# A change to a kernel

A Trainium2 kernel in raw Bass. Each change is traced through the code before it is run; then its result is given, and at the end why.

## The inputs

The reference program's inputs, by name, type and shape:

~~~text
x: float32 [16, 256, 128]
ctx_1024: float32 [16, 64, 128]
mask_BxSxS2_bf1: bool [16, 256, 64]
mask_BxS2_bf1: bool [16, 64]
L0_xattn_Wq: float32 [128, 128]
L0_xattn_Wkv: float32 [128, 256]
L0_xattn_Wo: float32 [128, 128]
L0_ffn_w_gate: float32 [384, 128]
L0_ffn_w_up: float32 [384, 128]
L0_ffn_w_down: float32 [128, 384]
L1_xattn_Wq: float32 [128, 128]
L1_xattn_bq: float32 [128]
L1_xattn_Wk: float32 [128, 128]
L1_xattn_bk: float32 [128]
L1_xattn_Wv: float32 [128, 128]
L1_xattn_bv: float32 [128]
L1_xattn_Wo: float32 [128, 128]
L1_xattn_bo: float32 [128]
L1_ffn_expert_sel: float32 [16, 128]
L1_ffn_keys: float32 [16, 128, 32]
L1_ffn_values: float32 [16, 32, 128]
L1_ffn_route_scale: float32 [1]
L2_xattn_Wq: float32 [128, 128]
L2_xattn_bq: float32 [128]
L2_xattn_Wkv: float32 [128, 256]
L2_xattn_bkv: float32 [256]
L2_xattn_Wo: float32 [128, 128]
L2_xattn_bo: float32 [128]
L2_ffn_Wg: float32 [128, 512]
L2_ffn_bg: float32 [512]
L2_ffn_Wu: float32 [128, 512]
L2_ffn_bu: float32 [512]
L2_ffn_Wd: float32 [512, 128]
L2_ffn_bd: float32 [128]
L2_ffn_Wq: float32 [128, 512]
L2_ffn_keys: float32 [4, 64, 2, 64]
L2_ffn_down_embed: float32 [512, 128]
L2_ffn_up_embed: float32 [512, 128]
L3_xattn_wq_w: float32 [128, 128]
L3_xattn_wk_w: float32 [128, 128]
L3_xattn_wv_w: float32 [128, 128]
L3_xattn_dense_w: float32 [128, 128]
L3_xattn_wq_b: float32 [128]
L3_xattn_wk_b: float32 [128]
L3_xattn_wv_b: float32 [128]
L3_xattn_dense_b: float32 [128]
L3_ffn_gate_w: float32 [8, 128]
L3_ffn_gate_bias: float32 [8]
L3_ffn_w1: float32 [8, 128, 128]
L3_ffn_w3: float32 [8, 128, 128]
L3_ffn_w2: float32 [8, 128, 128]
L3_ffn_sw1: float32 [256, 128]
L3_ffn_sw3: float32 [256, 128]
L3_ffn_sw2: float32 [128, 256]
~~~

## The kernel

This version passes the check below. Parts that the changes do not touch are left out, as marked.

~~~python
from contextlib import ExitStack
import concourse.bass as bass
import numpy as np
from concourse import mybir
F32 = mybir.dt.float32
BF16 = mybir.dt.bfloat16
U8 = mybir.dt.uint8
I16 = mybir.dt.int16
U16 = mybir.dt.uint16
ALU = mybir.AluOpType
ACT = mybir.ActivationFunctionType
AX = mybir.AxisListType
ds = bass.ds
P = 128
B, SQ, SK, D = 16, 256, 64, 128
N_TILES = B * SQ // P
N_GROUPS = N_TILES // 4
GT = 4
GN = GT * P
# ... lines 20 to 28 left out
MOE1_E, MOE1_H, MOE1_K = 16, 32, 4
# ... lines 30 to 32 left out
E3 = 8
TOPK3 = 2
# ... lines 35 to 53 left out
def build(nc, dram):
    with ExitStack() as ctx:
# ... lines 56 to 58 left out
        def S(name):
            if name not in sems:
                sems[name] = ctx.enter_context(nc.semaphore(name))
            return sems[name]
        X = sb("X", [P, N_TILES, D])
        stats = sb("stats", [P, N_TILES, 6])
        W = {}
        pack_sb = {}
        big = sb("big", [P, 2 * N_GROUPS * NC0 * GN])
        HALF = N_GROUPS * NC0 * GN
# ... lines 69 to 88 left out
        gbias3 = sb("gbias3", [P, E3])
        rscale = sb("rscale", [P, 1])
        lnw = sb("lnw", [P, 10, N_TILES])
        hrow = sb("hrow", [P, 2, GN])
        hT = sb("hT", [P, 2, GN])
        qs = sb("qs", [P, 32])
        UP = big[:, 0:HALF].rearrange("p (g n) -> p g n", g=N_GROUPS)
        GATE = big[:, HALF:2 * HALF].rearrange("p (g n) -> p g n", g=N_GROUPS)
        class Carve:
            def __init__(self, limit=2 * HALF):
                self.at, self.limit = 0, limit
# ... lines 100 to 106 left out
        def bank(i):
            return psum[:, i, :]
        def tile_of(A, t):
            return A[:, ds(t, 1), :].rearrange("p a b -> p (a b)")
        def per_group(eng, body, first=0):
            with eng.Fori(0, N_GROUPS // 2 - 1) as k:
                for j in range(2):
                    body(2 * k + j, j, False)
            for g in (N_GROUPS - 2, N_GROUPS - 1):
                body(g, g % 2, g == N_GROUPS - 1)
        def groups2(eng, body):
            with eng.Fori(0, N_GROUPS // 2 - 1) as k:
                for j in range(2):
                    body(2 * k + j, j, True, True)
            body(N_GROUPS - 2, 0, True, False)
            body(N_GROUPS - 1, 1, False, False)
# ... lines 123 to 134 stand in the diff
        def at(s, name):
            return sum(count(x, name) for x in SUB[:SUB.index(s)])
        def settle(eng):
            eng.sem_inc(S("settled"), 1)
# ... lines 139 to 142 left out
                eng.wait_ge(chain, counter[0])
            return step
# ... lines 145 to 155 stand in the diff
            dve.tensor_tensor(diff, me, mo, ALU.subtract).then_inc(ln, 1)
            dve.scalar_tensor_tensor(out=var, in0=ve, scalar=D * LN_EPS, in1=vo, op0=ALU.add, op1=ALU.add).then_inc(ln, 1)
            dve.tensor_tensor(mn, me, mo, ALU.add).then_inc(ln, 1)
            dve.wait_ge(ln, n + 1)
            dve.scalar_tensor_tensor(out=sq, in0=diff, scalar=0.25, in1=diff, op0=ALU.mult, op1=ALU.mult).then_inc(ln, 1)
            dve.wait_ge(ln, n + 3)
            dve.tensor_scalar(mn, mn, 0.5, None, ALU.mult).then_inc(ln, 1)
# ... lines 163 to 168 stand in the diff
            dve.scalar_tensor_tensor(out=e, in0=e, scalar=-0.5, in1=var, op0=ALU.mult, op1=ALU.mult).then_inc(ln, 1)
            dve.wait_ge(ln, n + 7)
            dve.scalar_tensor_tensor(out=rs, in0=e, scalar=1.5, in1=y, op0=ALU.add, op1=ALU.mult).then_inc(ln, 1)
# ... lines 172 to 185 stand in the diff
                ins = dve.tensor_scalar(hrow[:, j, t * P:(t + 1) * P], tile_of(X, 4 * g + t),
                                        mean[:, ds(4 * g + t, 1)], rstd[:, ds(4 * g + t, 1)],
                                        ALU.subtract, ALU.mult)
            ins.then_inc(sem(s, "normed"), 1)
        def turn(pe, s, g, j, bank_free=None):
            pe.wait_ge(sem(s, "normed"), at(s, "normed") + g + 1)
            if bank_free is not None:
                pe.wait_ge(*bank_free)
            for t in range(GT):
                ins = pe.transpose(bank(0)[:, t * P:(t + 1) * P], hrow[:, j, t * P:(t + 1) * P], ident)
            ins.then_inc(sem(s, "turned"), 1)
        def take_turned(act, s, g, j):
            act.wait_ge(sem(s, "turned"), at(s, "turned") + g + 1 + 2)
            act.activation(hT[:, j, :], bank(0), ACT.Copy).then_inc(sem(s, "hT"), 1)
        def residual(dve, s, g, src, last_sub, ready):
            dve.wait_ge(*ready)
            if s in HAS_ROW:
                dve.wait_ge(sem(s, "biased"), at(s, "biased") + g + 1)
            xg = X[:, ds(4 * g, 4), :]
            dve.tensor_tensor(xg, xg, src.rearrange("p (t n) -> p t n", t=GT), ALU.add).then_inc(sem(s, "res"), 1)
            tail_stats(dve, s, g, last_sub)
        def tail_stats(dve, s, g, last_sub):
            if not last_sub:
                dve.wait_ge(sem(s, "res"), at(s, "res") + g + 1 + 1)
                for t in range(GT):
                    dve.bn_stats(tile_of(stats, 4 * g + t), tile_of(X, 4 * g + t)).then_inc(sem(s, "bn"), 1)
# ... lines 212 to 219 stand in the diff
            pool.wait_ge(S("rows"), 1)
            with pool.Fori(0, N_GROUPS) as g:
                pool.wait_ge(sem(s, "normed"), at(s, "normed") + g + 1)
                xg = X[:, ds(4 * g, 4), :]
                pool.tensor_tensor(xg, xg, row.unsqueeze(1).to_broadcast([P, GT, P]), ALU.add)\
                    .then_inc(sem(s, "biased"), 1)
# ... lines 226 to 245 left out
        class Heads:
            def __init__(self, s, scale, rope, keys):
                self.s, self.scale, self.rope, self.keys = s, scale, rope, keys
                self.ahead = 4 if rope else 3
                a = Carve()
                self.kbd = a.take(B * 256).rearrange("p (b n) -> p b n", b=B)
                self.kbd16 = a.take(B * 512, BF16).rearrange("p (b u n) -> p b u n", b=B, u=2)
                self.V2 = a.take(B * P).rearrange("p (b n) -> p b n", b=B)
                self.vw = [a.take(256) for _ in range(2)]
                self.pt = [a.take(2048) for _ in range(2)]
                self.qT = [a.take(256) for _ in range(self.ahead)]
                self.q16 = [a.take(256, BF16) for _ in range(2)]
                self.nm = [a.take(256) for _ in range(2)]
                self.nmT = [a.take(256, BF16) for _ in range(2)]
                self.oT = [a.take(256) for _ in range(2)]
                self.rz = a.take(256)
                if rope:
                    self.kT, self.t1, self.t2 = a.take(B * SK), a.take(512), a.take(512)
                    self.qe, self.qse = [a.take(256) for _ in range(2)], [a.take(256) for _ in range(2)]
                if keys:
                    self.km16, self.kmT = a.take(B * SK, BF16), a.take(B)
        heads = {
# ... lines 268 to 271 left out
        def query_taken(L, n):
            return (S("att_qe"), n) if L.rope else (hs("q16"), hat(L.s, "q16") + n)
        def heads_pool(pool, L):
            s = L.s
            pool.wait_ge(S("rows"), 1)
            pool.wait_ge(sem(s, "go"), at(s, "go") + 1)
# ... lines 278 to 281 left out
                pool.wait_ge(sem(s, "normed"), at(s, "normed") + g + 1)
                xg = X[:, ds(4 * g, 4), :]
                pool.tensor_tensor(xg, xg, row.unsqueeze(1).to_broadcast([P, GT, P]), ALU.add)\
                    .then_inc(sem(s, "biased"), 1)
# ... lines 286 to 317 left out
            else:
                for g in range(N_GROUPS):
# ... lines 320 to 326 stand in the diff
            pe.wait_ge(sem(s, "go"), at(s, "go") + 1)
            def K(i):
# ... lines 329 to 344 left out
                pe.wait_ge(sem(s, "hT"), at(s, "hT") + b // 2 + 1)
# ... lines 346 to 416 left out
                    pe.wait_ge(sem(s, "res"), at(s, "res") + b // 2 + 1)
# ... lines 418 to 445 left out
            for b in range(B + 2):
# ... lines 447 to 454 left out
                if b + L.ahead < B:
                    Q(b + L.ahead)
                if b + 2 < B:
# ... lines 458 to 467 stand in the diff
                act.activation(L.V2[:, 4 * i:4 * i + 4, :].rearrange("p b n -> p (b n)"), bank(5), ACT.Copy)\
                    .then_inc(hs("v"), 1)
            def keys16(i):
                act.wait_ge(hs("k"), hat(s, "k") + 4 * i + 4)
                act.activation(L.kbd16[:, 8 * i:8 * i + 8, 1, :], L.kbd[:, 8 * i:8 * i + 8, :], ACT.Copy,
                               scale=W["umask"][:, 1:2]).then_inc(hs("ka"), 1)
# ... lines 474 to 500 left out
            def exp(b, half):
# ... lines 502 to 504 left out
                act.activation(L.pt[b % 2][:, 1024 * half:1024 * half + 1024],
                               psum[:, 1 + 2 * half:3 + 2 * half, :].rearrange("p c n -> p (c n)"), ACT.Exp,
                               bias=L.kmT[:, b:b + 1] if L.keys else 0.0, scale=L.scale).then_inc(hs("pt"), 1)
            def norm_half(b):
# ... lines 509 to 512 left out
                    act.wait_ge(sem(s, "turned"), at(s, "turned") + g + 1)
                for t in (2, 3) if hf else (0, 1):
                    ins = act.activation(hrow[:, g % 2, t * P:(t + 1) * P], tile_of(X, 4 * g + t), ACT.Identity,
                                         scale=rstd[:, ds(4 * g + t, 1)], bias=shifted[:, ds(4 * g + t, 1)])
                if hf:
                    ins.then_inc(sem(s, "normed"), 1)
# ... lines 519 to 546 left out
            for b in range(B):
# ... lines 548 to 552 left out
                if b + L.ahead < B:
                    takeQ(b + L.ahead)
                if L.rope and b + 3 < B:
                    rotated16(b + 3)
# ... lines 557 to 564 stand in the diff
            def keys(i):
# ... lines 566 to 599 left out
            def res(g):
                residual(dve, s, g, bank(7), False, (hs("o_ps"), hat(s, "o_ps") + 2 * g + 2))
            normalise(dve, s, 0, 0)
            if L.keys:
                dve.wait_ge(S("ld_kmask"), 32)
                dve.tensor_scalar(L.km16, kmrow_u8[:, :], 1.0, MASKED, ALU.subtract, ALU.mult).then_inc(hs("mask"), 1)
                dve.tensor_scalar(L.kmT, kmT_u8[:, :], 1.0, MASKED, ALU.subtract, ALU.mult).then_inc(hs("mask"), 1)
# ... lines 607 to 613 left out
            for b in range(B + 2):
                if b + 2 < B:
                    mx(b + 2, 0)
                    mx(b + 2, 1)
                if b == 0:
# ... lines 619 to 628 stand in the diff
        vw0 = a0m.take(B * 130).rearrange("p (b h n) -> p b h n", b=B, h=2)
        m16 = a0m.take(N_TILES * P, BF16).rearrange("p (t n) -> p t n", t=N_TILES)
# ... lines 631 to 641 left out
            pe.sem_inc(sem(s, "turned"), 2)
# ... lines 643 to 653 left out
                turn(pe, s, g, g % 2, (sem(s, "hT"), at(s, "hT") + g) if g else None)
            def Q(g):
                pe.wait_ge(sem(s, "hT"), at(s, "hT") + g + 1)
# ... lines 657 to 707 left out
                    pe.wait_ge(sem(s, "res"), at(s, "res") + g + 1)
# ... lines 709 to 741 left out
        def att0_act(act):
            s = "a0"
            def keys(i):
                act.wait_ge(hs("k_ps"), i + 1)
                for h in range(2):
                    act.activation(kbd[:, 8 * i:8 * i + 8, h * SK:(h + 1) * SK],
                                   bank(3 + i).rearrange("p (b k) -> p b k", k=SK), ACT.Copy,
                                   scale=W["kmask64"][:, h:h + 1]).then_inc(hs("k"), 1)
# ... lines 750 to 796 left out
            dve.sem_inc(sem(s, "res"), 1)
# ... lines 798 to 820 left out
                    .then_inc(sem(s, "res"), 1)
# ... lines 822 to 835 left out
            dve.sem_inc(sem(s, "stats"), 1)
# ... lines 837 to 850 left out
            dve.sem_inc(sem(nxt, "go"), 1)
# ... lines 852 to 871 left out
                    pool.wait_ge(sem(s, "ln"), 2 * LN_STEPS)
                pool.wait_ge(sem(s, "turned"), at(s, "turned") + g + 1)
# ... lines 874 to 877 left out
                ins.then_inc(sem(s, "normed"), 1)
# ... lines 879 to 942 left out
        def f0_dve(dve):
# ... lines 944 to 950 left out
            bc = lambda a: a.unsqueeze(1).to_broadcast([P, 2, N_TILES])
# ... lines 952 to 966 left out
                dve.wait_ge(sem(s, "turned"), at(s, "turned") + g + 1)
                dve.tensor_copy(hrow[:, g % 2, :], xq[g % 2]).then_inc(sem(s, "normed"), 1)
# ... lines 969 to 1097 left out
        def f0_pe(pe):
# ... lines 1099 to 1101 left out
                    turn(pe, "f0", g + 1, 1 - g % 2, (sem("f0", "hT"), at("f0", "hT") + g + 1))
                pe.wait_ge(sem("f0", "hT"), at("f0", "hT") + g + 1)
# ... lines 1104 to 1112 left out
            for g in range(N_GROUPS):
                pe.wait_ge(S("f0_oq"), g + 1)
                if g >= 2:
                    pe.wait_ge(sem("f0", "res"), at("f0", "res") + g)
                for t in range(GT):
                    for c in range(NC0):
                        ins = pe.matmul(bank(7 - g % 2)[:, t * P:(t + 1) * P],
                                        prod_f[g % 2][:, c * GN + t * P:c * GN + (t + 1) * P],
# ... lines 1121 to 1144 stand in the diff
                def keys(t):
                    pe.wait_ge(S("f1_hid"), 4 * g + t + 1)
                    pe.matmul(bank(2 + t % 2), hT[:, j, t * P:(t + 1) * P], W["f1_keys"], start=True, stop=True)\
# ... lines 1148 to 1157 left out
                        pe.wait_ge(sem("f1", "res"), at("f1", "res") + g + 1)
# ... lines 1159 to 1174 left out
                tr(3)
                val(2)
# ... lines 1177 to 1190 stand in the diff
                for t in range(GT):
                    act.wait_ge(S("f1_tr"), 4 * g + t + 1)
                    if t >= 2:
# ... lines 1194 to 1228 stand in the diff
                if t >= 2:
                    dve.wait_ge(S("f1_tr"), 4 * g + t - 1)
# ... lines 1231 to 1234 left out
            def res(g):
                residual(dve, s, g, bank(7), False, (S("f1_val"), 4 * g + 4))
            def body(g, j):
                fixed = isinstance(g, int)
                hidden(g, 0)
                hidden(g, 1)
                if not (fixed and g == 0):
                    res(g - 1)
# ... lines 1243 to 1249 stand in the diff
            with dve.Fori(0, 2) as k:
                body(2 * k + 1, 1)
                body(2 * k + 2, 0)
            for g in range(5, N_GROUPS):
                body(g, g % 2)
# ... lines 1255 to 1260 stand in the diff
        ew_all = f2.take(GT * NH2 * 512)
        ew = [ew_all[:, t * NH2 * 512:(t + 1) * NH2 * 512] for t in range(GT)]
        ew_v = ew_all.rearrange("p (t n) -> p t n", t=GT)
        aT = f2.take(4 * 512).rearrange("p (c n) -> p c n", c=4)
# ... lines 1265 to 1283 left out
        def f2_pe(pe):
# ... lines 1285 to 1290 left out
                pe.wait_ge(sem(s, "hT"), at(s, "hT") + G + 1)
# ... lines 1292 to 1303 left out
                    pe.wait_ge(sem(s, "res"), at(s, "res") + g + 1)
# ... lines 1305 to 1309 left out
            def body(g, j, one_more, two_more):
# ... lines 1311 to 1354 left out
        def f2_act(act):
# ... lines 1356 to 1376 left out
            def exps(G, t):
# ... lines 1378 to 1380 left out
                for h in range(NH2):
                    if not (isinstance(G, int) and G == 0 and 4 * t + h < 2):
                        act.wait_ge(S("f2_mw"), 16 * G + 4 * t + h - 1)
                    act.activation(bank(EX_BANK + h % 2), ssum[t][:, h * 512:(h + 1) * 512], ACT.Exp,
                                   bias=shift2[:, t * NH2 + h:t * NH2 + h + 1]).then_inc(S("f2_ew"), 1)
            def norm(g, j):
                act.wait_ge(sem(s, "turned"), at(s, "turned") + g + 1)
                for t in range(GT):
                    ins = act.activation(hrow[:, j, t * P:(t + 1) * P], tile_of(X, 4 * g + t), ACT.Identity,
                                         scale=rstd[:, ds(4 * g + t, 1)], bias=shifted[:, ds(4 * g + t, 1)])
                ins.then_inc(sem(s, "normed"), 1)
# ... lines 1392 to 1400 left out
            def body(g, j, one_more, two_more):
                act.wait_ge(S("f2_pwT"), 4 * g + 1)
                for c in range(4):
                    act.wait_ge(S("f2_g_ps"), 4 * g + c + 1)
                    if c:
                        act.wait_ge(S("f2_aT"), 4 * g + c)
                    act.activation(sl[c % 2], bank(3), ACT.Silu, bias=col("f2_bg%d" % c)).then_inc(S("f2_sl"), 1)
                    act.wait_ge(S("f2_e_ps"), 4 * g + c + 1)
                    act.activation(sgT[:, c, :], bank(5), ACT.Silu).then_inc(S("f2_sg"), 1)
                    if c == 1 and two_more:
                        norm(g + 2, j)
                if one_more:
                    act.preload_act_table_set("natural_log_exp_and_others")
                if two_more:
                    take_turned(act, s, g + 2, j)
                if one_more:
                    logs(g + 1)
                    logz(g + 1)
                for t in range(GT):
                    if one_more:
                        exps(g + 1, t)
                    if two_more:
                        sims(g + 2, t, g + 1)
            groups2(act, body)
        def f2_pool(pool):
# ... lines 1426 to 1443 left out
            def bias(g):
                pool.wait_ge(sem(s, "normed"), at(s, "normed") + g + 1)
                xg = X[:, ds(4 * g, 4), :]
                pool.tensor_tensor(xg, xg, row.unsqueeze(1).to_broadcast([P, GT, P]), ALU.add)\
                    .then_inc(sem(s, "biased"), 1)
# ... lines 1449 to 1465 left out
        def f2_dve(dve):
# ... lines 1467 to 1529 left out
            def body(g, j, one_more, two_more):
                if one_more:
                    top(g + 1, 0)
                for c in range(4):
                    n = 4 * g + c
                    dve.wait_ge(S("f2_sl"), n + 1 + 1)
                    dve.wait_ge(S("f2_u_ps"), n + 1)
                    dve.scalar_tensor_tensor(out=aT[:, c, :], in0=bank(4 + 2 * (c % 2)),
                                             scalar=col("f2_bu%d" % c), in1=sl[c % 2],
                                             op0=ALU.add, op1=ALU.mult).then_inc(S("f2_aT"), 1)
                    if one_more:
                        best(g + 1, c)
                        if c < 3:
                            top(g + 1, c + 1)
                    if c == 1:
                        total(g)
                if one_more:
                    less_best(g + 1)
                    z(g + 1)
                    shift(g + 1)
                for t in range(GT):
                    dve.wait_ge(S("f2_tr"), 4 * g + t + 1)
                    dve.wait_ge(S("f2_sg"), 4 * g + 4 + 1)
                    if t >= 2:
                        dve.wait_ge(S("f2_o_ps"), 4 * g + t - 1)
                    dve.tensor_tensor(pwT[t % 2].rearrange("p (c n) -> p c n", c=4),
                                      bank(6 - 2 * (t % 2)).rearrange("p (c n) -> p c n", c=4),
                                      sgT[:, :, t * P:(t + 1) * P], ALU.mult).then_inc(S("f2_pwT"), 1)
                    if one_more:
                        weigh(g + 1, t)
                residual(dve, s, g, bank(7), False, (S("f2_o_ps"), 4 * g + 4))
            groups2(dve, body)
# ... lines 1562 to 1567 stand in the diff
        s3 = f3.take(GT * 4).rearrange("p (i t) -> p i t", i=4)
# ... lines 1569 to 1586 stand in the diff
                    pe.wait_ge(S("f3_sil"), n + 1)
                    pe.matmul(bank(1 + e % 2), W["f3_w1"][:, e * P:(e + 1) * P], hT[:, j, :], start=True, stop=True)\
                        .then_inc(S("f3_1_ps"), 1)
                    pe.wait_ge(S("f3_hid"), n + 1)
                    pe.matmul(bank(3 + e % 2), W["f3_w3"][:, e * P:(e + 1) * P], hT[:, j, :], start=True, stop=True)\
                        .then_inc(S("f3_3_ps"), 1)
# ... lines 1593 to 1598 stand in the diff
                    for t in range(GT):
# ... lines 1600 to 1607 left out
                for e in range(1, CH3):
                    up(e)
                    down(e - 1)
                    if e == 4 and not last:
                        turn(pe, s, g + 1, 1 - j, (sem("f3", "hT"), at("f3", "hT") + g + 1))
# ... lines 1613 to 1627 stand in the diff
                    act.wait_ge(S("f3_1_ps"), n + 1)
                    act.wait_ge(S("f3_hid"), n + 1)
                    act.activation(sil3[e % 2], bank(1 + e % 2), ACT.Silu).then_inc(S("f3_sil"), 1)
# ... lines 1631 to 1673 stand in the diff
                    dve.wait_ge(S("f3_sil"), n + 1 + 2)
# ... lines 1675 to 1678 left out
                def add(e):
                    n = CH3 * g + e
                    dve.wait_ge(S("f3_y_ps"), n + 1)
                    for t in range(GT):
                        xt = tile_of(X, 4 * g + t)
                        if e:
                            dve.wait_ge(S("f3_x"), 4 * (E3 * g + e - 1) + t + 1)
                        dve.scalar_tensor_tensor(out=xt, in0=bank(5 + e % 2)[:, t * P:(t + 1) * P],
                                                 scalar=gate3[:, t * E3 + e:t * E3 + e + 1], in1=xt,
                                                 op0=ALU.mult, op1=ALU.add).then_inc(S("f3_x"), 1)
                    dve.wait_ge(S("f3_x"), 4 * (E3 * g + e) + 4)
                    dve.sem_inc(S("f3_y"), 1)
                hid(0)
                for e in range(1, CH3):
                    hid(e)
# ... lines 1694 to 1700 stand in the diff
                xg = X[:, ds(4 * g, 4), :]
                dve.tensor_tensor(xg, xg, bank(5).rearrange("p (t n) -> p t n", t=GT), ALU.add)\
                    .then_inc(S("f3_y"), 1)
                dve.wait_ge(S("f3_y"), 9 * g + 9 + 2)
                dve.sem_inc(sem("f3", "res"), 1)
            groups2(dve, body)
        def setup_dve(dve):
            dve.wait_ge(S("ld_const"), 16)
            dve.memset(qs[:, 14:32], 0.0).then_inc(S("cst"), 1)
            dve.memset(qs[:, 13:14], ROUND).then_inc(S("cst"), 1)
# ... lines 1711 to 1715 left out
            dve.sem_inc(sem("a0", "stats"), 1)
# ... lines 1717 to 1722 left out
        def rows_finish_dve(dve):
# ... lines 1724 to 1731 left out
            dve.sem_inc(S("rows"), 1)
            dve.sem_inc(S("f2_simw"), 1)
        def rows_pe(pe):
# ... lines 1735 to 1740 left out
            for c in range(8):
# ... lines 1742 to 1747 stand in the diff
            x_in = dram["x"].rearrange("(t p) d -> p t d", p=P)
            sp.dma_start(X[:, 0:LN0, :], x_in[:, 0:LN0, :]).then_inc(S("ld_x"), 16)
            sp.dma_start(pack_sb["const"][:, :], dram["pack_const"]).then_inc(S("ld_const"), 16)
            sp.dma_start(pack_sb["a0"][:, :], dram["pack_a0"]).then_inc(S("ld_a0"), 16)
            sp.dma_start(ctx_sb[:, :, :].rearrange("p b k -> p (b k)"), dram["ctx"]).then_inc(S("ld_ctx"), 16)
            sp.dma_start(mask_u8[:, :], dram["mask"]).then_inc(S("ld_mask"), 16)
            sp.dma_start(X[:, LN0:N_TILES, :], x_in[:, LN0:N_TILES, :]).then_inc(S("ld_x"), 16)
            sp.dma_start(kmrow_u8[:, :], dram["kmrow"].to_broadcast([P, B * SK])).then_inc(S("ld_kmask"), 16)
            sp.dma_start(kmT_u8[:, :], dram["kmT"]).then_inc(S("ld_kmask"), 16)
            sp.dma_start(pack_sb["f0"][:, :], dram["pack_f0"]).then_inc(S("ld_f0"), 16)
            sp.dma_start(rows_bc[:, :], dram["rows"].to_broadcast([P, 4 * P])).then_inc(S("ld_rows"), 16)
            sp.dma_start(gbias3[:, :], dram["gbias"].to_broadcast([P, E3])).then_inc(S("ld_rows"), 16)
# ... lines 1760 to 1765 left out
            with sp.Fori(0, N_GROUPS) as g:
                sp.wait_ge(sem("f3", "res"), at("f3", "res") + g + 1 + 1)
                sp.dma_start(dram["out"].rearrange("(g t p) d -> p g t d", p=P, t=GT)[:, ds(g, 1)]
                             .rearrange("p a t d -> p (a t) d"), X[:, ds(4 * g, 4), :]).then_inc(S("stored"), 16)
            sp.wait_ge(S("stored"), 16 * N_GROUPS)
        @block.vector
        def _(dve):
            setup_dve(dve)
            for s, nxt in (("a0", "f0"), ("a1", "f1"), ("a2", "f2"), ("a3", "f3")):
                if s == "a0":
                    ln_finish_dve(dve, s)
# ... lines 1777 to 1784 stand in the diff
            act.wait_ge(S("cst"), 3)
            for s, nxt in (("a0", "f0"), ("a1", "f1"), ("a2", "f2"), ("a3", "f3")):
                if s == "a0":
                    ln_finish_act(act, s)
# ... lines 1789 to 1796 stand in the diff
            pe.wait_ge(S("cst"), 3)
            for s, nxt in (("a0", "f0"), ("a1", "f1"), ("a2", "f2"), ("a3", "f3")):
                if s == "a0":
                    att0_pe(pe)
# ... lines 1801 to 1807 stand in the diff
            pool.wait_ge(S("ld_const"), 16)
# ... lines 1809 to 1826 left out
    for n, L in (("q", SQ), ("k", SK)):
# ... lines 1828 to 1903 left out
~~~

## The check

Each version is built for the chip and then run in the instruction-level simulator with its race detector on. The run must end, and the outputs must be finite and agree with the reference within bounds. A version can fail by a data race, a semaphore race, a deadlock, NaN or inf, wrong values, a read of memory that it has not written, or a refusal by the build. The simulator fills memory that was never written with NaN and refuses most reads of bytes that still belong to an earlier tile.

## Change 1, to the kernel above

~~~diff
--- before.py
+++ after.py
@@ -123,12 +123,19 @@
         SUB = ("a0", "f0", "a1", "f1", "a2", "f2", "a3", "f3")
         HAS_ROW = {"a1": 0, "a2": 1, "a3": 2, "f2": 3}
         LN0 = 12
+        EARLY = 24
+        LN_PARTS = {"a0": ((0, LN0), (LN0, N_TILES)), "f1": ((0, EARLY), (EARLY, N_TILES)),
+                    "f3": ((0, EARLY), (EARLY, N_TILES))}
         LN_STEPS = 10
         ALL = dict(stats=1, ln=LN_STEPS, var=1, std=1, normed=N_GROUPS, turned=N_GROUPS, hT=N_GROUPS, biased=N_GROUPS,
                    res=N_GROUPS, bn=N_TILES, go=1)
+        def ln_parts(s):
+            return LN_PARTS.get(s, ((0, N_TILES),))
         def count(s, name):
+            if name in ("stats", "ln", "var", "std"):
+                return ALL[name] * len(ln_parts(s))
             if s == "a0":
-                return ALL[name] * (2 if name in ("stats", "ln", "var", "std") else 0 if name in ("biased", "go") else 1)
+                return 0 if name in ("biased", "go") else ALL[name]
             return 0 if (name == "biased" and s not in HAS_ROW) or (name == "go" and s[0] == "f") else ALL[name]
         def sem(s, name):
             return S(s + "_go" if name == "go" and s[0] == "f" else "all_" + name)
@@ -145,11 +152,11 @@
         mean, rstd, shifted, rlevel = lnw[:, 0, :], lnw[:, 1, :], lnw[:, 8, :], lnw[:, 9, :]
         ext_all = sb("ext", [P, 4, N_TILES])
         ext, normext = ext_all[:, 0:2, :], ext_all[:, 2:4, :]
-        def ln_finish_dve(dve, s, k=0):
-            lo, hi = ((0, LN0), (LN0, N_TILES))[k] if s == "a0" else (0, N_TILES)
+        def ln_var_dve(dve, s, k=0):
+            lo, hi = ln_parts(s)[k]
             me, mo, ve, vo = (stats[:, lo:hi, i] for i in (1, 4, 2, 5))
-            diff, sq, var, y, e = (lnw[:, i, lo:hi] for i in (2, 3, 4, 6, 7))
-            mn, rs, sh = (a[:, lo:hi] for a in (mean, rstd, shifted))
+            diff, sq, var = (lnw[:, i, lo:hi] for i in (2, 3, 4))
+            mn = mean[:, lo:hi]
             n = at(s, "ln") + k * LN_STEPS
             ln = sem(s, "ln")
             dve.wait_ge(sem(s, "stats"), at(s, "stats") + k + 1)
@@ -163,6 +170,12 @@
             dve.wait_ge(ln, n + 4)
             dve.scalar_tensor_tensor(out=var, in0=var, scalar=1.0 / D, in1=sq, op0=ALU.mult, op1=ALU.add)\
                 .then_inc(sem(s, "var"), 1)
+        def ln_rstd_dve(dve, s, k=0):
+            lo, hi = ln_parts(s)[k]
+            var, y, e = (lnw[:, i, lo:hi] for i in (4, 6, 7))
+            mn, rs, sh = (a[:, lo:hi] for a in (mean, rstd, shifted))
+            n = at(s, "ln") + k * LN_STEPS
+            ln = sem(s, "ln")
             dve.wait_ge(sem(s, "std"), at(s, "std") + k + 1)
             dve.tensor_tensor(e, y, y, ALU.mult).then_inc(ln, 1)
             dve.wait_ge(ln, n + 6)
@@ -172,14 +185,25 @@
             dve.wait_ge(ln, n + 8)
             dve.scalar_tensor_tensor(out=sh, in0=mn, scalar=-1.0, in1=rs, op0=ALU.mult, op1=ALU.mult).then_inc(ln, 2)
             dve.wait_ge(ln, n + LN_STEPS)
+        def ln_finish_dve(dve, s, k=0):
+            ln_var_dve(dve, s, k)
+            ln_rstd_dve(dve, s, k)
         def ln_finish_act(act, s, k=0):
-            lo, hi = ((0, LN0), (LN0, N_TILES))[k] if s == "a0" else (0, N_TILES)
+            lo, hi = ln_parts(s)[k]
             if s[0] == "a" and k == 0:
                 act.preload_act_table_set("natural_log_exp_and_others")
             act.wait_ge(sem(s, "var"), at(s, "var") + k + 1)
             act.activation(lnw[:, 5, lo:hi], lnw[:, 4, lo:hi], ACT.Ln).then_inc(S("all_lnv"), 1)
-            act.wait_ge(S("all_lnv"), SUB.index(s) + k + (s != "a0") + 1)
+            act.wait_ge(S("all_lnv"), at(s, "var") + k + 1)
             act.activation(lnw[:, 6, lo:hi], lnw[:, 5, lo:hi], ACT.Exp, scale=-0.5).then_inc(sem(s, "std"), 1)
+        def normalise_act(act, s, g, j, k=0):
+            act.wait_ge(sem(s, "ln"), at(s, "ln") + LN_STEPS * (k + 1))
+            act.wait_ge(sem(s, "normed"), at(s, "normed") + g)
+            act.wait_ge(sem(s, "turned"), at(s, "turned") + g + 1)
+            for t in range(GT):
+                ins = act.activation(hrow[:, j, t * P:(t + 1) * P], tile_of(X, 4 * g + t), ACT.Identity,
+                                     scale=rstd[:, ds(4 * g + t, 1)], bias=shifted[:, ds(4 * g + t, 1)])
+            ins.then_inc(sem(s, "normed"), 1)
         def normalise(dve, s, g, j):
             dve.wait_ge(sem(s, "turned"), at(s, "turned") + g + 1)
             for t in range(GT):
@@ -212,8 +236,8 @@
                 for i, op in enumerate((ALU.max, ALU.min) if s == "a0" else ()):
                     dve.tensor_reduce(ext[:, i, ds(4 * g, GT)], X[:, ds(4 * g, GT), :], AX.X, op)\
                         .then_inc(S("f0_ext"), 1)
-        def stats_done(dve, s, nxt):
-            dve.wait_ge(sem(s, "bn"), at(s, "bn") + N_TILES)
+        def stats_done(dve, s, nxt, k=0):
+            dve.wait_ge(sem(s, "bn"), at(s, "bn") + ln_parts(nxt)[k][1])
             dve.sem_inc(sem(nxt, "stats"), 1)
         def bias_rows(pool, s):
             row = addrow[:, HAS_ROW[s], :]
@@ -320,7 +344,10 @@
                     weights(2 * g)
                     weights(2 * g + 1)
                     rows(g)
-        def heads_pe(pe, L):
+        class Ahead:
+            def __init__(self, s):
+                self.s, self.early = s, len(ln_parts(s)) == 2
+        def heads_pe(pe, L, nxt):
             s = L.s
             pe.wait_ge(S("ld_" + s), 16)
             pe.wait_ge(S("ld_ctx"), 16)
@@ -458,10 +485,14 @@
                     MX(b + 2, 1)
                 if 1 <= b <= B:
                     PV(b - 1, 1)
+                if b == B and nxt.early:
+                    nxt.logits0(pe)
                 if b >= 2:
                     O(b - 2)
+                if b == B - 1 and nxt.early:
+                    turn(pe, nxt.s, 0, 0, query_taken(L, B))
                 turn_ahead(b)
-        def heads_act(act, L):
+        def heads_act(act, L, nxt):
             s = L.s
             def values(i):
                 act.wait_ge(hs("v_ps"), hat(s, "v_ps") + i + 1)
@@ -557,8 +588,15 @@
                 take_ahead(b)
                 if b == 2:
                     keys16(1)
+                if b == B - 2 and nxt.early:
+                    ln_finish_act(act, nxt.s, 0)
+            if nxt.early:
+                normalise_act(act, nxt.s, 1, 1)
+                take_turned(act, nxt.s, 0, 0)
+                nxt.probs0(act)
         def heads_dve(dve, L, nxt):
             s = L.s
+            early = nxt.early
             v = lambda a: a.rearrange("p (b k) -> p b k", k=SK)
             c = [0]
             step = link(dve, hs("prep"), c)
@@ -619,10 +657,18 @@
                     keys(1)
                 if 1 <= b <= B:
                     norm(b - 1)
+                if b == B - 2 and early:
+                    ln_rstd_dve(dve, nxt.s, 0)
+                    normalise(dve, nxt.s, 0, 0)
+                if b == B and early:
+                    nxt.gates0(dve)
                 if b >= 2 and b % 2:
                     res((b - 3) // 2)
-            stats_done(dve, s, nxt)
-            dve.sem_inc(sem(nxt, "go"), 1)
+                if b == B - 3 and early:
+                    stats_done(dve, s, nxt.s, 0)
+                    ln_var_dve(dve, nxt.s, 0)
+            stats_done(dve, s, nxt.s, int(early))
+            dve.sem_inc(sem(nxt.s, "go"), 1)
         a0m = Carve()
         kbd = a0m.take(B * P).rearrange("p (b n) -> p b n", b=B)
         kbd16 = a0m.take(B * P, BF16).rearrange("p (b n) -> p b n", b=B)
@@ -1121,24 +1167,55 @@
                                         f0w["down"][:, c * P:(c + 1) * P], start=(c == 0), stop=(c == NC0 - 1))
                 ins.then_inc(S("f0_o_ps"), 1)
         f1 = Carve()
+        f1.at = f1.limit - 2280
         prob1 = [f1.take(GT * MOE1_E) for _ in range(2)]
         top1 = f1.take(GT * 8).rearrange("p (t k) -> p t k", t=GT)
         f1s = f1.take(GT * 2).rearrange("p (i t) -> p i t", i=2)
         gate1 = f1.take(GT * MOE1_E)
         hid1 = [f1.take(512) for _ in range(2)]
         hidT1 = [f1.take(512) for _ in range(2)]
+        def f1_logits(pe, g, j):
+            pe.wait_ge(sem("f1", "hT"), at("f1", "hT") + g + 1)
+            if isinstance(g, int) and g == 0:
+                pe.wait_ge(S("ld_f1"), 16)
+            else:
+                pe.wait_ge(S("f1_ex"), g)
+            for t in range(GT):
+                ins = pe.matmul(bank(1)[:, t * MOE1_E:(t + 1) * MOE1_E], hT[:, j, t * P:(t + 1) * P],
+                                W["f1_sel"], start=True, stop=True)
+            ins.then_inc(S("f1_lg"), 1)
+        def f1_exps(act, g, j):
+            act.wait_ge(S("f1_lg"), g + 1)
+            act.activation(prob1[j], bank(1)[:, 0:GT * MOE1_E], ACT.Exp, scale=-1.0).then_inc(S("f1_ex"), 1)
+        def f1_gates(dve, g, j):
+            pr = prob1[j].rearrange("p (t e) -> p t e", t=GT)
+            ga = gate1.rearrange("p (t e) -> p t e", t=GT)
+            dve.wait_ge(S("f1_ex"), g + 1)
+            dve.tensor_scalar(prob1[j], prob1[j], 1.0, None, ALU.add).then_inc(S("f1_g"), 1)
+            dve.wait_ge(S("f1_g"), 8 * g + 1)
+            dve.reciprocal(prob1[j], prob1[j]).then_inc(S("f1_g"), 1)
+            dve.wait_ge(S("f1_g"), 8 * g + 2)
+            settle(dve)
+            for t in range(GT):
+                dve.max(top1[:, t, :], pr[:, t, :]).then_inc(S("f1_top"), 1)
+            dve.wait_ge(S("f1_top"), 4 * g + 4)
+            dve.tensor_reduce(f1s[:, 0, :], top1[:, :, 0:MOE1_K], AX.X, ALU.add).then_inc(S("f1_g"), 1)
+            dve.tensor_tensor(ga, pr, top1[:, :, MOE1_K - 1:MOE1_K].to_broadcast([P, GT, MOE1_E]), ALU.is_ge)\
+                .then_inc(S("f1_g"), 1)
+            dve.wait_ge(S("f1_g"), 8 * g + 3)
+            dve.tensor_scalar(f1s[:, 0, :], f1s[:, 0, :], 1e-9, None, ALU.max).then_inc(S("f1_g"), 1)
+            dve.wait_ge(S("f1_g"), 8 * g + 5)
+            dve.reciprocal(f1s[:, 1, :], f1s[:, 0, :]).then_inc(S("f1_g"), 1)
+            dve.tensor_tensor(ga, ga, pr, ALU.mult).then_inc(S("f1_g"), 1)
+            dve.wait_ge(S("f1_g"), 8 * g + 7)
+            dve.scalar_tensor_tensor(out=ga, in0=ga, scalar=rscale[:, 0:1],
+                                     in1=f1s[:, 1, :].unsqueeze(2).to_broadcast([P, GT, MOE1_E]),
+                                     op0=ALU.mult, op1=ALU.mult).then_inc(S("f1_g"), 1)
+            dve.wait_ge(S("f1_g"), 8 * g + 8)
         def f1_pe(pe):
             s = "f1"
-            pe.wait_ge(S("ld_f1"), 16)
-            turn(pe, s, 0, 0)
             def logits(g, j):
-                pe.wait_ge(sem("f1", "hT"), at("f1", "hT") + g + 1)
-                pe.wait_ge(S("f1_prob"), g + 1)
-                for t in range(GT):
-                    ins = pe.matmul(bank(1)[:, t * MOE1_E:(t + 1) * MOE1_E], hT[:, j, t * P:(t + 1) * P],
-                                    W["f1_sel"], start=True, stop=True)
-                ins.then_inc(S("f1_lg"), 1)
-            logits(0, 0)
+                f1_logits(pe, g, j)
             def body(g, j, last):
                 if not last:
                     turn(pe, s, g + 1, 1 - j, (sem("f1", "hT"), at("f1", "hT") + g + 1))
@@ -1177,14 +1254,7 @@
                 val(3)
             per_group(pe, body)
         def f1_act(act):
-            act.sem_inc(S("f1_prob"), 1)
             act.sem_inc(S("f1_hidT"), 2)
-            act.activation(qs[:, 30:31], qs[:, 31:32], ACT.Sigmoid)
-            take_turned(act, "f1", 0, 0)
-            def probs(g, j):
-                act.wait_ge(S("f1_lg"), g + 1)
-                act.activation(prob1[j], bank(1)[:, 0:GT * MOE1_E], ACT.Sigmoid).then_inc(S("f1_prob"), 1)
-            probs(0, 0)
             def body(g, j, last):
                 if not last:
                     take_turned(act, "f1", g + 1, 1 - j)
@@ -1194,35 +1264,16 @@
                         act.wait_ge(S("f1_val"), 4 * g + t - 1)
                     act.activation(hidT1[t % 2], bank(4 + t % 2), ACT.Copy).then_inc(S("f1_hidT"), 1)
                     if t == 1 and not last:
-                        probs(g + 1, 1 - j)
-            per_group(act, body)
+                        f1_exps(act, g + 1, 1 - j)
+            body(0, 0, False)
+            ln_finish_act(act, "f1", 1)
+            with act.Fori(0, 3) as k:
+                body(2 * k + 1, 1, False)
+                body(2 * k + 2, 0, False)
+            body(N_GROUPS - 1, 1, True)
         def f1_dve(dve):
             s = "f1"
             dve.sem_inc(S("f1_hid"), 2)
-            normalise(dve, s, 0, 0)
-            normalise(dve, s, 1, 1)
-            def gates(g, j):
-                pr = prob1[j].rearrange("p (t e) -> p t e", t=GT)
-                ga = gate1.rearrange("p (t e) -> p t e", t=GT)
-                dve.wait_ge(S("f1_prob"), g + 1 + 1)
-                settle(dve)
-                for t in range(GT):
-                    dve.max(top1[:, t, :], pr[:, t, :]).then_inc(S("f1_top"), 1)
-                dve.wait_ge(S("f1_top"), 4 * g + 4)
-                dve.tensor_reduce(f1s[:, 0, :], top1[:, :, 0:MOE1_K], AX.X, ALU.add).then_inc(S("f1_g"), 1)
-                dve.tensor_tensor(ga, pr, top1[:, :, MOE1_K - 1:MOE1_K].to_broadcast([P, GT, MOE1_E]), ALU.is_ge)\
-                    .then_inc(S("f1_g"), 1)
-                dve.wait_ge(S("f1_g"), 6 * g + 1)
-                dve.tensor_scalar(f1s[:, 0, :], f1s[:, 0, :], 1e-9, None, ALU.max).then_inc(S("f1_g"), 1)
-                dve.wait_ge(S("f1_g"), 6 * g + 3)
-                dve.reciprocal(f1s[:, 1, :], f1s[:, 0, :]).then_inc(S("f1_g"), 1)
-                dve.tensor_tensor(ga, ga, pr, ALU.mult).then_inc(S("f1_g"), 1)
-                dve.wait_ge(S("f1_g"), 6 * g + 5)
-                dve.scalar_tensor_tensor(out=ga, in0=ga, scalar=rscale[:, 0:1],
-                                         in1=f1s[:, 1, :].unsqueeze(2).to_broadcast([P, GT, MOE1_E]),
-                                         op0=ALU.mult, op1=ALU.mult).then_inc(S("f1_g"), 1)
-                dve.wait_ge(S("f1_g"), 6 * g + 6)
-            gates(0, 0)
             ga = gate1.rearrange("p (t e) -> p t e", t=GT)
             def hidden(g, t):
                 dve.wait_ge(S("f1_h_ps"), 4 * g + t + 1)
@@ -1243,7 +1294,9 @@
                 hidden(g, 2)
                 hidden(g, 3)
                 if not (fixed and g == N_GROUPS - 1):
-                    gates(g + 1, 1 - j)
+                    f1_gates(dve, g + 1, 1 - j)
+                if fixed and g == 0:
+                    ln_finish_dve(dve, s, 1)
                 if not (fixed and g >= N_GROUPS - 2):
                     normalise(dve, s, g + 2, j)
             body(0, 0)
@@ -1255,6 +1308,10 @@
             res(N_GROUPS - 1)
             stats_done(dve, s, "a2")
             dve.sem_inc(sem("a2", "go"), 1)
+        ahead_f1 = Ahead("f1")
+        ahead_f1.logits0 = lambda pe: f1_logits(pe, 0, 0)
+        ahead_f1.probs0 = lambda act: f1_exps(act, 0, 0)
+        ahead_f1.gates0 = lambda dve: f1_gates(dve, 0, 0)
         f2 = Carve()
         sim = f2.take(GT * 512)
         ssum = [f2.take(NH2 * 512) for _ in range(GT)]
@@ -1562,6 +1619,7 @@
             stats_done(dve, s, "a3")
             dve.sem_inc(sem("a3", "go"), 1)
         f3 = Carve()
+        f3.at = f3.limit - 2304
         p3 = [f3.take(GT * E3) for _ in range(2)]
         w3b = f3.take(GT * E3)
         top3 = f3.take(GT * 8).rearrange("p (t k) -> p t k", t=GT)
@@ -1569,18 +1627,58 @@
         gate3 = f3.take(GT * E3)
         sil3 = [f3.take(512) for _ in range(2)]
         hid3 = [f3.take(512) for _ in range(2)]
+        def f3_bank(g):
+            return bank(5 if isinstance(g, int) and g == 0 else 7)
+        def f3_logits(pe, g, j):
+            pe.wait_ge(sem("f3", "hT"), at("f3", "hT") + g + 1)
+            if isinstance(g, int) and g == 0:
+                pe.wait_ge(S("ld_f3"), 16)
+            else:
+                pe.wait_ge(S("f3_p"), g)
+            for t in range(GT):
+                ins = pe.matmul(f3_bank(g)[:, t * E3:(t + 1) * E3], hT[:, j, t * P:(t + 1) * P], W["f3_gate"],
+                                start=True, stop=True)
+            ins.then_inc(S("f3_lg"), 1)
+        def f3_exps(act, g, j):
+            act.wait_ge(S("f3_mx"), g + 1)
+            act.activation(p3[j], p3[j], ACT.Exp).then_inc(S("f3_ex"), 1)
+        v3 = lambda a: a.rearrange("p (t e) -> p t e", t=GT)
+        def f3_gates(dve, g, j):
+            bc = lambda a: a.unsqueeze(2).to_broadcast([P, GT, E3])
+            if isinstance(g, int) and g == 0:
+                dve.wait_ge(S("ld_rows"), 48)
+            dve.wait_ge(S("f3_lg"), g + 1)
+            dve.tensor_reduce(s3[:, 0, :], v3(f3_bank(g)[:, 0:GT * E3]), AX.X, ALU.max).then_inc(S("f3_g"), 1)
+            dve.wait_ge(S("f3_g"), 9 * g + 1)
+            dve.tensor_tensor(v3(p3[j]), v3(f3_bank(g)[:, 0:GT * E3]), bc(s3[:, 0, :]), ALU.subtract)\
+                .then_inc(S("f3_mx"), 1)
+            dve.wait_ge(S("f3_ex"), g + 1)
+            dve.tensor_reduce(s3[:, 1, :], v3(p3[j]), AX.X, ALU.add).then_inc(S("f3_g"), 1)
+            dve.wait_ge(S("f3_g"), 9 * g + 2)
+            dve.reciprocal(s3[:, 2, :], s3[:, 1, :]).then_inc(S("f3_g"), 1)
+            dve.wait_ge(S("f3_g"), 9 * g + 3)
+            dve.tensor_tensor(v3(p3[j]), v3(p3[j]), bc(s3[:, 2, :]), ALU.mult).then_inc(S("f3_p"), 1)
+            dve.wait_ge(S("f3_p"), g + 1)
+            dve.tensor_tensor(v3(w3b), v3(p3[j]), gbias3[:, :].unsqueeze(1).to_broadcast([P, GT, E3]), ALU.add)\
+                .then_inc(S("f3_g"), 1)
+            dve.wait_ge(S("f3_g"), 9 * g + 4)
+            settle(dve)
+            for t in range(GT):
+                dve.max(top3[:, t, :], w3b[:, t * E3:(t + 1) * E3]).then_inc(S("f3_g"), 1)
+            dve.wait_ge(S("f3_g"), 9 * g + 8)
+            dve.tensor_tensor(v3(gate3), v3(w3b), top3[:, :, TOPK3 - 1:TOPK3].to_broadcast([P, GT, E3]), ALU.is_ge)\
+                .then_inc(S("f3_g"), 1)
+            dve.wait_ge(S("f3_g"), 9 * g + 9)
+            dve.tensor_tensor(gate3, gate3, p3[j], ALU.mult).then_inc(S("f3_gate"), 1)
+            dve.wait_ge(S("f3_gate"), g + 1)
+        ahead_f3 = Ahead("f3")
+        ahead_f3.logits0 = lambda pe: f3_logits(pe, 0, 0)
+        ahead_f3.probs0 = lambda act: f3_exps(act, 0, 0)
+        ahead_f3.gates0 = lambda dve: f3_gates(dve, 0, 0)
         def f3_pe(pe):
             s = "f3"
-            pe.wait_ge(S("ld_f3"), 16)
-            turn(pe, s, 0, 0)
             def logits(g, j):
-                pe.wait_ge(sem("f3", "hT"), at("f3", "hT") + g + 1)
-                pe.wait_ge(S("f3_p"), g + 1)
-                for t in range(GT):
-                    ins = pe.matmul(bank(7)[:, t * E3:(t + 1) * E3], hT[:, j, t * P:(t + 1) * P], W["f3_gate"],
-                                    start=True, stop=True)
-                ins.then_inc(S("f3_lg"), 1)
-            logits(0, 0)
+                f3_logits(pe, g, j)
             def body(g, j, last):
                 def up(e):
                     n = CH3 * g + e
@@ -1593,6 +1691,9 @@
                 def down(e):
                     n = CH3 * g + e
                     pe.wait_ge(S("f3_hid"), n + 1 + 2)
+                    if isinstance(g, int) and g == 0 and e == 0:
+                        pe.wait_ge(S("f3_mx"), 1)
+                        pe.wait_ge(sem(s, "res"), at(s, "res") + 1)
                     if e < CH3 - 1:
                         pe.wait_ge(S("f3_y"), 9 * g + (e + 1 if e else 2))
                     bk = bank(5 + min(e, E3) % 2)
@@ -1613,15 +1714,14 @@
                     if e == CH3 - 2 and not last:
                         logits(g + 1, 1 - j)
                 down(CH3 - 1)
-            per_group(pe, body)
+            body(0, 0, False)
+            with pe.Fori(0, 3) as k:
+                body(2 * k + 1, 1, False)
+                body(2 * k + 2, 0, False)
+            body(N_GROUPS - 1, 1, True)
         def f3_act(act):
-            act.sem_inc(S("f3_p"), 1)
             act.sem_inc(S("f3_sil"), 2)
-            take_turned(act, "f3", 0, 0)
-            def probs(g, j):
-                act.wait_ge(S("f3_mx"), g + 1)
-                act.activation(p3[j], p3[j], ACT.Exp).then_inc(S("f3_ex"), 1)
-            probs(0, 0)
+            ln_finish_act(act, "f3", 1)
             def body(g, j, last):
                 for e in range(CH3):
                     n = CH3 * g + e
@@ -1631,43 +1731,13 @@
                     if e == 4 and not last:
                         take_turned(act, "f3", g + 1, 1 - j)
                 if not last:
-                    probs(g + 1, 1 - j)
+                    f3_exps(act, g + 1, 1 - j)
             per_group(act, body)
         def f3_dve(dve):
             s = "f3"
-            dve.wait_ge(S("ld_rows"), 48)
             for n, v in (("hid", 2), ("y", 2)):
                 dve.sem_inc(S("f3_" + n), v)
-            normalise(dve, s, 0, 0)
-            normalise(dve, s, 1, 1)
-            v3 = lambda a: a.rearrange("p (t e) -> p t e", t=GT)
-            bc = lambda a: a.unsqueeze(2).to_broadcast([P, GT, E3])
-            def gates(g, j):
-                dve.wait_ge(S("f3_lg"), g + 1)
-                dve.tensor_reduce(s3[:, 0, :], v3(bank(7)[:, 0:GT * E3]), AX.X, ALU.max).then_inc(S("f3_g"), 1)
-                dve.wait_ge(S("f3_g"), 9 * g + 1)
-                dve.tensor_tensor(v3(p3[j]), v3(bank(7)[:, 0:GT * E3]), bc(s3[:, 0, :]), ALU.subtract)\
-                    .then_inc(S("f3_mx"), 1)
-                dve.wait_ge(S("f3_ex"), g + 1)
-                dve.tensor_reduce(s3[:, 1, :], v3(p3[j]), AX.X, ALU.add).then_inc(S("f3_g"), 1)
-                dve.wait_ge(S("f3_g"), 9 * g + 2)
-                dve.reciprocal(s3[:, 2, :], s3[:, 1, :]).then_inc(S("f3_g"), 1)
-                dve.wait_ge(S("f3_g"), 9 * g + 3)
-                dve.tensor_tensor(v3(p3[j]), v3(p3[j]), bc(s3[:, 2, :]), ALU.mult).then_inc(S("f3_p"), 1)
-                dve.wait_ge(S("f3_p"), g + 1 + 1)
-                dve.tensor_tensor(v3(w3b), v3(p3[j]), gbias3[:, :].unsqueeze(1).to_broadcast([P, GT, E3]), ALU.add)\
-                    .then_inc(S("f3_g"), 1)
-                dve.wait_ge(S("f3_g"), 9 * g + 4)
-                settle(dve)
-                for t in range(GT):
-                    dve.max(top3[:, t, :], w3b[:, t * E3:(t + 1) * E3]).then_inc(S("f3_g"), 1)
-                dve.wait_ge(S("f3_g"), 9 * g + 8)
-                dve.tensor_tensor(v3(gate3), v3(w3b), top3[:, :, TOPK3 - 1:TOPK3].to_broadcast([P, GT, E3]), ALU.is_ge)\
-                    .then_inc(S("f3_g"), 1)
-                dve.wait_ge(S("f3_g"), 9 * g + 9)
-                dve.tensor_tensor(gate3, gate3, p3[j], ALU.mult).then_inc(S("f3_gate"), 1)
-                dve.wait_ge(S("f3_gate"), g + 1)
-            gates(0, 0)
+            ln_finish_dve(dve, s, 1)
             def body(g, j, one_more, two_more):
                 def hid(e):
                     n = CH3 * g + e
@@ -1694,7 +1764,7 @@
                     if e - 1 < E3:
                         add(e - 1)
                 if one_more:
-                    gates(g + 1, 1 - j)
+                    f3_gates(dve, g + 1, 1 - j)
                 if two_more:
                     normalise(dve, s, g + 2, j)
                 dve.wait_ge(S("f3_y_ps"), CH3 * g + CH3)
@@ -1742,6 +1812,7 @@
                 ins = pe.matmul(bank(6)[:, c * NK2:(c + 1) * NK2], W["f2_wqT"][0:64, c * P:(c + 1) * P],
                                 W["f2_keysT"][0:64, c * NK2:(c + 1) * NK2], start=True, stop=True)
             ins.then_inc(S("bvwo"), 1)
+        ahead = {"f1": ahead_f1, "f2": Ahead("f2"), "f3": ahead_f3}
         block = ctx.enter_context(nc.Block())
         @block.sync
         def _(sp):
@@ -1777,8 +1848,9 @@
                     att0_dve(dve, nxt)
                 else:
                     ln_finish_dve(dve, s)
-                    heads_dve(dve, heads[s], nxt)
-                ln_finish_dve(dve, nxt)
+                    heads_dve(dve, heads[s], ahead[nxt])
+                if nxt in ("f0", "f2"):
+                    ln_finish_dve(dve, nxt)
                 {"f0": f0_dve, "f1": f1_dve, "f2": f2_dve, "f3": f3_dve}[nxt](dve)
         @block.scalar
         def _(act):
@@ -1789,8 +1861,9 @@
                     att0_act(act)
                 else:
                     ln_finish_act(act, s)
-                    heads_act(act, heads[s])
-                ln_finish_act(act, nxt)
+                    heads_act(act, heads[s], ahead[nxt])
+                if nxt in ("f0", "f2"):
+                    ln_finish_act(act, nxt)
                 {"f0": f0_act, "f1": f1_act, "f2": f2_act, "f3": f3_act}[nxt](act)
         @block.tensor
         def _(pe):
@@ -1801,7 +1874,7 @@
                     pe.wait_ge(S("f0_wr"), 3)
                     rows_pe(pe)
                 else:
-                    heads_pe(pe, heads[s])
+                    heads_pe(pe, heads[s], ahead[nxt])
                 {"f0": f0_pe, "f1": f1_pe, "f2": f2_pe, "f3": f3_pe}[nxt](pe)
         @block.gpsimd
         def _(pool):
~~~

### Trace

**Step 1, the hunks.**
- LN tables: `ln_parts`, `count`. The counters stats/ln/var/std double for f1 and f3, and every `at` shifts.
- `ln_finish_dve` is split into `ln_var_dve` and `ln_rstd_dve`. The `all_lnv` wait is renumbered. `normalise_act` is new (hrow, normed).
- `stats_done` takes k and a partial bn count.
- `Ahead`; `heads_pe` gains `logits0` (b=16) and a turn into bank 0 (b=15).
- `heads_act` gains part 0 at b=14, then group 1's normalise, hT[0] and an exp.
- `heads_dve` gains stats/var at b=13, rstd/normalise at b=14 and gates at b=16.
- f1: the carve moves to `limit - 2280`; sigmoid becomes exp, add, reciprocal; f1_g goes from 6 to 8 per group; f1_prob becomes f1_ex. On ACT part 1 follows body(0).
- f3: the carve moves to `limit - 2304`; group 0's logits go to bank 5; PE body(0) is peeled; part 1 comes at the start.
- Dispatch passes `ahead[nxt]` and keeps `ln_finish` only for f0 and f2.

**Step 2, counters.** Do the LN counts still add up? `var` gives a0 2, f0 1, a1 1, f1 2, so at(f1)=4 and its two `all_lnv` waits are 5 and 6. at(a2)=6 gives 7. ACT increments once per call, so the numbers match. The ln increments are diff, var, mn, sq, mn = 5, then 6, 7, 8, and +2 = 10. Part 1 begins at n=at+10. The local `n` and `ln` are redefined in the second half, as are y, e, mn, rs and sh. `sh` reads mn (increment 5) after `wait_ge(ln, n + 8)`. The names and counts hold.

**Step 3, is part 0 complete?** `res((b-3)//2)` runs at b=3 (group 0), 9 (group 3), 13 (group 5). At b=13 it precedes `stats_done(dve, s, nxt.s, 0)`, so bn reaches at+24 = EARLY. b=15 and b=17 do groups 6 and 7, and the last call waits at+32. Tiles 0..23 are final, because `residual` waits for `biased` before adding. att0 and the f subs pass a string with k=0, for which `ln_parts(nxt)[0][1]` is 32.

**Step 4, are lnw and stats overwritten too early?** The old rstd and shifted of tiles 8..23 are read by ACT's `norm_half`. Q(14) is issued at PE b=11 (ahead=3) or b=10, and needs hT of group 7, so every norm of this sub precedes it. res(5) waits O(11), issued at PE b=13. The matmuls complete in order, so `hs("o_ps")` orders the overwrite.

**Step 5, hrow, normed and turned.** turned carries an initial 2. `normalise(f1,0,0)` waits at+1, meaning this sub's turns through group 6, the last reader of hrow[0]. `normalise_act` waits at+2, meaning group 7 as well, which frees hrow[1]. Could DVE's normed increment stand in for ACT's group 7? By Step 4, ACT's increment precedes O(11), hence DVE b=14. `normalise_act` waits normed at+1, so group 1 comes after group 0. DVE's group 2 in f1 follows `f1_gates(1)`, which waits f1_ex 2, behind PE's turn of group 1. In f3 the same path runs through `f3_gates(g + 1)`. No wait has two possible sources.

**Step 6, the tail as a cycle hunt.**
- DVE b=13 emits var. ACT b=14 emits std. DVE b=14 does rstd and normed at+1. PE b=15 turns. ACT after its loop does group 1 and hT. PE b=16 does PV(15) and then logits. ACT exp follows. DVE b=16 runs gates after `norm(15)`.
- PV(15) needs exp(15), which ACT has issued before its tail.
- O(14) stands behind `logits0`, which waits only for ACT's hT. ACT's tail waits for DVE b=14 and PE b=15, both earlier.
- For f3, `probs0` waits f3_mx from DVE b=16, which waits f3_lg from PE b=16. DVE's `norm(15)` needs PV(15), issued ahead of the logits.
No cycle appears in the printed lines. The waits inside the omitted loop bodies cannot be checked.

**Step 7, banks at the tail.** The bank 0 turn waits `query_taken(L, B)`, all 16 queries. hT[0] is overwritten after turned, which is behind Q(12) and Q(13) on PE. f1's logits take bank 1, whose last printed reader is exp(15, 0). ACT issues that exp before the hT copy on which `f1_logits` waits, and ScalarE is FIFO. f3 uses bank 5. Its printed use in heads is the values copy `bank(5)` in preparation, long over. Where MX and PV write is left out. If PV(15) used bank 5, `norm(15)` would be unprotected; no printed line shows that, so this stays a reservation.

**Step 8, the carve.** f1 takes 128+32+8+64+1024+1024 = 2280 floats, exactly the tail. f3 takes 64+32+32+16+32+2048 = 2224 of 2304. Heads takes, in floats, 4096+4096+2048+512+4096+1024+256+512+256+512+256 = 17664, plus 3072 for rope and 528 for keys, 21264 at most. `big` holds 8192·NC0. Heads fitted before, so NC0 is at least 3 and the tail starts at 22296 or later. With bf16 halved, as the rearranges imply, the two are disjoint. f2 and f0 also use `big`, but their work precedes a3's and a1's tails through `go`.

**Step 9, f1 in operation.**
- f1_g: add 1, reciprocal 2, reduce 3, is_ge 4, max 5, reciprocal 6, mult 7, final 8. The waits 1, 2, 3, 5, 7, 8 cover each RAW among these, and the `f1_top` wait covers the reads of `top1`; the is_ge (4) is covered before `tensor_tensor(ga, ga, pr)` by wait 5.
- 1/(1+exp(-x)) is the sigmoid; the exp writes SBUF and the operands are legal.
- Logits of g wait f1_ex ≥ g, so bank 1 of g-1 has been read.
- prob1[1 - j] is rewritten by ACT for g+1 after f1_tr of g. That is behind DVE's hidden(g), which is behind gates(g) and gates(g-1).
- Part 1: ACT finishes body(0), which needs tr(3) and val(1). DVE supplies hidden(0..3) and gates(1) before blocking in `ln_finish_dve`. Nothing waits backward. The first normalise from part 1 is group 6, much later.
- ACT's trips: 0, then 1..6, then 7.

**Step 10, f3 in operation.** ACT opens with part 1; DVE posts hid and y and then runs part 1, so they meet. PE's up(0) uses banks 1 and 3; exp(15) is behind hT. down(0) overwrites bank 5 and waits f3_mx 1. It also waits res at+1, which with the initial 1 means all eight of a3; that frees bank 7 before `logits(1)`. Both bank 5 readers are done: the reduce precedes the subtract that posts f3_mx. For g≥1, logits wait f3_p ≥ g. f3_p now starts at 0, and DVE's g+1 agrees. A register g never equals group 0, because `g + 1` starts at 1 and PE peels trip 0. gbias3 is covered by `ld_rows` 48.

**Step 11, loads.** `ld_f1` and `ld_f3` are now waited inside the attention tail. The DMA waits at lines 1760 to 1765 are left out, so whether such a load waits for a late event cannot be judged.

**Step 12, weighing.** No printed line yields a fault. The riskiest new access is the bank 7 logits write of f3 group 1 against a3's last residual, closed by `pe.wait_ge(sem(s, "res"), at(s, "res") + 1)`. The residual doubts are bank 5 against an unseen PV and the unseen load gating. The forecast is a pass; if it fails, a race on bank 5 would likely be met first.

Verdict before the run: it passes the check (chance of passing: 75 in 100).

### Result

The version passed the check. It also gave the right result on a Trainium2 chip.

## Why change 1 passed

A near version failed with a semaphore race:

~~~text
SemaphoreRace: PE (I-7902) waits for semaphore $125 all_normed >= 25, which can be met by Activation (I-4711) (incremented it to 25) and also by DVE (I-972) (incremented it to 26): on hardware the wait may pass after either.
~~~

From that version to this one:

~~~diff
--- before.py
+++ after.py
@@ -199,4 +199,5 @@
         def normalise_act(act, s, g, j, k=0):
             act.wait_ge(sem(s, "ln"), at(s, "ln") + LN_STEPS * (k + 1))
+            act.wait_ge(sem(s, "normed"), at(s, "normed") + g)
             act.wait_ge(sem(s, "turned"), at(s, "turned") + g + 1)
             for t in range(GT):
~~~

The weak place is the hand-over of group 0 and group 1 of f1 to two engines that increment one counter. DVE runs `normalise(dve, nxt.s, 0, 0)` into hrow[0]. ACT runs `normalise_act(act, nxt.s, 1, 1)` into hrow[1]. Both start from the same finished LN part, and their `turned` waits only say that older hrow readers are done. Neither orders one engine behind the other.

With a0, f0 and a1 counting 8 each, at("f1","normed") is 24. PE's `turn(pe, nxt.s, 0, 0, ...)` therefore waits for 25, which must mean group 0.

The near version lacks `act.wait_ge(sem(s, "normed"), at(s, "normed") + g)`. Its message gives exactly this: `all_normed >= 25`, met by Activation (I-4711) at 25 or by DVE (I-972) at 26. The three instructions are likely f1's first turn, ACT's group 1 and DVE's group 0. PE could then transpose hrow[0] before DVE has written it.

With the line, ACT waits for 25, so DVE supplies 25 and ACT 26. Later DVE increments follow through `f1_ex` for group 1. f3 uses the same helper, so the near version lacks the line there too; its message names only the f1 wait. The message fits the rule that an increment which a wait does not count, but which could meet it in place of one that it counts, must be ordered after that wait or after the increments that it counts.

The trace in hindsight. Step 5 decided it: it quotes the order of `normalise_act` behind group 0 and checks DVE's group 2 as well. Step 12 ranks the bank 7 write as riskiest instead.

Step 8 is false in "the tail starts at 22296 or later": 24576 - 2304 = 22272 for f3; 22296 is f1's. 22272 still lies above 21264. Step 6 is false in "which waits only for ACT's hT": for group 0 `f1_logits` and `f3_logits` also wait for `ld_f1` and `ld_f3`, as Step 11 says. Step 1 is false in "every `at` shifts": only the LN counters of the subs after f1 shift, and `at("f1", "var")` stays 4. Step 10 is false in "exp(15) is behind hT": ACT issues exp(15) before the hT copy, as Step 7 says.

Step 7's bank 5 doubt, the omitted waits of Step 6 and the load gating of Step 11 rested on left-out lines. The pass settles them for the check, and the correct chip run found no harm.

To carry over. When a change splits successive groups between two engines that increment one shared semaphore, check for every wait value that each increment it does not count is ordered after the wait or after the increments it counts, for example because the second engine waits for the first one's count before its own increment.
